# A change to a kernel

A Trainium2 kernel in Tile. Each change is traced through the code before it is run; then its result is given, and at the end why.

## The inputs

From the reference program:

~~~python
kernel_name = 'mk_conv_seq_d4_conv_nhwc128_d1afa3'
~~~

The reference program's inputs, by name, type and shape:

~~~text
x: float32 [4, 64, 64, 128]
L0_conv_qkv_w: float32 [128, 384]
L0_conv_qkv_b: float32 [384]
L0_conv_proj_w: float32 [128, 128]
L0_conv_proj_b: float32 [128]
L0_conv_rpb: float32 [4, 13, 13]
L0_conv_g1_w: float32 [128, 64]
L0_conv_g1_b: float32 [64]
L0_conv_g2_w: float32 [64, 1]
L0_conv_g2_b: float32 [1]
L1_conv_gn_scale: float32 [128]
L1_conv_gn_bias: float32 [128]
L1_conv_wq: float32 [128, 128]
L1_conv_bq: float32 [128]
L1_conv_wk: float32 [128, 128]
L1_conv_bk: float32 [128]
L1_conv_wv: float32 [128, 128]
L1_conv_bv: float32 [128]
L1_conv_wo: float32 [128, 128]
L1_conv_bo: float32 [128]
L2_conv_W_left: float32 [128, 128]
L2_conv_b_left: float32 [128]
L2_conv_W_right: float32 [128, 128]
L2_conv_b_right: float32 [128]
L2_conv_W_gate: float32 [128, 128]
L2_conv_b_gate: float32 [128]
L2_conv_W_eq: float32 [128, 128]
L2_conv_b_eq: float32 [128]
L2_conv_W_out: float32 [128, 128]
L2_conv_b_out: float32 [128]
L2_conv_ln_scale: float32 [128]
L2_conv_ln_bias: float32 [128]
L3_conv_Win: float32 [128, 512]
L3_conv_conv_w: float32 [256, 1, 3, 3]
L3_conv_conv_b: float32 [256]
L3_conv_Wxproj: float32 [256, 10]
L3_conv_dt_weight: float32 [4, 256, 8]
L3_conv_A_log: float32 [1024, 1]
L3_conv_D_param: float32 [1024]
L3_conv_dt_bias: float32 [1024]
L3_conv_gamma: float32 [256]
L3_conv_beta: float32 [256]
L3_conv_Wout: float32 [256, 128]
~~~

## The kernel

This version passes the check below. Parts that the changes do not touch are left out, as marked.

~~~python
from contextlib import ExitStack
import concourse.bass as bass
import concourse.tile as tile
from concourse import mybir
from concourse.masks import make_identity
from concourse._compat import with_exitstack
F32 = mybir.dt.float32
AF = mybir.ActivationFunctionType
ALU = mybir.AluOpType
AX = mybir.AxisListType
PSUM = bass.MemoryType.PSUM
DRAM = bass.MemoryType.DRAM
P = 128
B, H, W, C = 4, 64, 64, 128
L = H * W
NT = L // P
CH = 512
NCH = L // CH
HEADS, HD, KS = 4, 32, 7
NEG = -1.0e30
GH = 64
DI = 256
RANK = 8
NDBL = RANK + 2
MA = {}
MB = {}
COL = {}
ROW = {}
def _layout(into, parts):
    at = 0
    for name, n in parts:
        into[name] = (at, at + n)
        at += n
    return at
NMA = _layout(MA, [("qkv", 384), ("proj", 128), ("g1", GH), ("wq", 128), ("wk", 128), ("wv", 128), ("wo", 128),
                   ("left", 128), ("right", 128), ("gate", 128), ("eq", 128), ("out", 128), ("group", 128), ("cmask", 64)])
NMB = _layout(MB, [("win", 512), ("wout", 256), ("wx", 2 * NDBL)])
NCOL = _layout(COL, [("bq0", 1), ("bk0", 1), ("g1b", 1), ("g2w", 1), ("gn_s", 1), ("gn_b", 1), ("bq", 1), ("bk", 1),
                     ("b_left", 1), ("b_right", 1), ("b_gate", 1), ("b_eq", 1), ("ln_s", 1), ("ln_b", 1),
                     ("conv_b", 2), ("a_log", 8), ("d", 8), ("dt_b", 8), ("gamma", 2), ("beta", 2)])
NROW = _layout(ROW, [("bv0", 128), ("proj_b", 128), ("bv", 128), ("bo", 128), ("b_out", 128), ("g2b", 1)])
@with_exitstack
def conv_seq(ctx, tc, x, mata, matb, cols, rows, rpb, dtw, convw, sel, out):
# ... lines 44 to 46 left out
    dram = ctx.enter_context(tc.tile_pool(name="dram", bufs=1, space=DRAM))
    const = ctx.enter_context(tc.tile_pool(name="const", bufs=1))
    x3_d = [dram.tile([P, L], F32, name=f"x3_d{b}") for b in range(B)]
    ident = const.tile([P, P], F32, name="ident")
    make_identity(nc, ident)
    col = const.tile([P, NCOL], F32, name="col")
    nc.sync.dma_start(col, cols)
    def cl(name, i=0, n=1, p=P):
        a = COL[name][0] + i
        return col[0:p, a:a + n]
# ... lines 57 to 59 left out
def layers_0_to_2(ctx, tc, xf, mata, rows, rpb, ident, cl, dram, x3_d):
    nc = tc.nc
    wp = ctx.enter_context(tc.tile_pool(name="wa", bufs=1))
    big = ctx.enter_context(tc.tile_pool(name="big", bufs=1))
    tmp = ctx.enter_context(tc.tile_pool(name="tmp", bufs=2))
    sml = ctx.enter_context(tc.tile_pool(name="sml", bufs=3))
    psp = ctx.enter_context(tc.tile_pool(name="psA", bufs=1, space=PSUM))
    def ps_s(shape, name):
        return psp.tile(shape, F32, name=name, tag="s", bufs=4)
    def ps_t(shape, name):
        return psp.tile(shape, F32, name=name, tag="t", bufs=2)
    def ps_o(shape, name):
        return psp.tile(shape, F32, name=name, tag="o", bufs=2)
    ma = wp.tile([P, NMA], F32, name="ma")
    nc.sync.dma_start(ma, mata)
    row = wp.tile([P, NROW], F32, name="row")
    nc.scalar.dma_start(row, rows.partition_broadcast(P))
    def m(name, p=P):
        return ma[0:p, MA[name][0]:MA[name][1]]
    def rw(name, tiles=None):
        r = row[:, ROW[name][0]:ROW[name][1]]
        return r if tiles is None else r.unsqueeze(1).to_broadcast([P, tiles, r.shape[-1]])
    def ring(shape, name):
        return big.tile(shape, F32, name=name, tag="ring", bufs=5)
    def load_x(b):
        xt = ring([P, NT, C], f"x_{b}")
        src = xf[b].rearrange("(j p) c -> p j c", p=P)
        for g in range(4):
            nc.sync.dma_start(xt[:, 8 * g:8 * g + 8, :], src[:, 8 * g:8 * g + 8, :])
        return xt
    x_next = load_x(0)
    BR, BW = 2 * KS + 1, W + 12
    bt_d = dram.tile([HEADS, BR, W, BW], F32, name="bt_d")
    flat = bt_d.rearrange("h r q k -> (h r q k)")
    n_all = HEADS * BR * W * BW
    zero = tmp.tile([P, n_all // P // 24], F32, name="zero", tag="zero", bufs=1)
# ... lines 96 to 104 left out
    NJ = 2 * KS
    bias_e = wp.tile([P, HEADS, NJ, W], F32, name="bias_e")
    bias_g = wp.tile([P, HEADS, 8, W], F32, name="bias_g")
# ... lines 108 to 119 left out
    w_le = wp.tile([P, P], F32, name="w_le")
    nc.vector.tensor_tensor(w_le, m("left"), m("eq"), ALU.add)
    b_le = wp.tile([P, 1], F32, name="b_le")
    nc.vector.tensor_tensor(b_le, cl("b_left"), cl("b_eq"), ALU.add)
    b_rs = wp.tile([P, 1], F32, name="b_rs")
    nc.vector.tensor_scalar(b_rs, cl("b_right"), float(W), None, ALU.mult)
    ones = wp.tile([P, P], F32, name="ones")
    nc.vector.memset(ones, 1.0)
    wv_t = wp.tile([P, P], F32, name="wv_t")
    wvo = wp.tile([P, P], F32, name="wvo")
    vrow = wp.tile([P, C], F32, name="vrow")
    bqk = wp.tile([P, 2], F32, name="bqk")
    spread = wp.tile([P, 2, P], F32, name="spread")
# ... lines 133 to 150 left out
    def transpose_tiles(src, j0, dst, evac):
        pt = ps_t([P, 4, P], "pt")
        for k in range(4):
            nc.tensor.transpose(pt[:, k, :], src[:, j0 + k, :], ident)
        evac(dst, pt.rearrange("p k t -> p (k t)"))
    def window(i):
        if 2 <= i < NT - 2:
            return (2 * i - 3) * W, 512, lambda h: bias_g[:, h], [(0, i - 2 + k) for k in range(4)]
        if i < 2:
            j0, first, blocks = 6 - 2 * i, 0, [(1, k) for k in range(4)]
        else:
            first = H - KS
            j0, blocks = first - 2 * i + 6, [(0, NT - 4 + k) for k in range(4)]
        return first * W, KS * W, lambda h: bias_e[:, h, j0:j0 + KS, :], blocks
    def layer_0(b, xt):
        xT = ring([P, L], f"xT_{b}")
        qT = big.tile([P, L], F32, name=f"qT0_{b}", tag="qT")
        kT = big.tile([P, L], F32, name=f"kT0_{b}", tag="kT")
        v = big.tile([P, NT + 4, C], F32, name=f"v0_{b}", tag="v")
        graw = sml.tile([P, NT], F32, name="graw", tag="graw", bufs=1)
        gate = sml.tile([P, NT], F32, name="gate", tag="gate", bufs=1)
        q0, k0 = MA["qkv"][0], MA["qkv"][0] + C
        for n in range(NCH):
# ... lines 174 to 183 left out
            g1 = tmp.tile([GH, CH], F32, name="g1", tag="g1")
# ... lines 185 to 202 left out
        def bias_in(i):
            gb = tmp.tile([P, C], F32, name="gb", tag="gb")
            nc.gpsimd.tensor_scalar(gb, rw("proj_b"), gate[:, i:i + 1], 1.0, ALU.mult, ALU.mult)
            nc.gpsimd.tensor_tensor(xt[:, i, :], xt[:, i, :], gb, ALU.add)
        def pin(ins):
            return tc.keep_in_program_order(ins)
        pairs, tiles = {}, {}
        class Tile0:
            pass
        def score(i):
# ... lines 213 to 217 left out
            t.mx = sml.tile([P, HEADS], F32, name="mx0", tag="mx0", bufs=4)
            t.sm = sml.tile([P, HEADS], F32, name="sm0", tag="sm0", bufs=4)
# ... lines 220 to 232 left out
        def soften(i):
            t = tiles[i]
            for h in range(HEADS):
                pin(nc.scalar.activation(
                    t.pr[:, h], t.pr[:, h], AF.Exp, bias=t.mx[:, h:h + 1], accum_out=t.sm[:, h:h + 1]
                ))
        def normalise(i):
            t = tiles[i]
            pin(nc.vector.reciprocal(t.sm, t.sm))
            for h in range(HEADS):
                nc.gpsimd.tensor_scalar(t.pr[:, h], t.pr[:, h], t.sm[:, h:h + 1], 1.0, ALU.mult, ALU.mult)
        def by_key(i, heads, ev):
            t = tiles[i]
            if heads[0] == 0:
                t.prT = []
            for h in heads:
                pt = ps_t([P, 4, P], "pt0")
                for k in range(4):
                    n = min(P, t.nk - k * P)
                    pin(nc.tensor.transpose(pt[0:n, k, :], t.pr[:, h, k * P:k * P + n], ident))
                prT = tmp.tile([P, 4, P], F32, name="prT0", tag="c512", bufs=9)
                if t.nk == 512:
                    pin(ev(prT, pt))
                else:
                    pin(ev(prT[:, 0:3, :], pt[:, 0:3, :]))
                    pin(ev(prT[0:64, 3, :], pt[0:64, 3, :]))
                t.prT.append(prT)
        def value(i):
            t = tiles[i]
            po = ps_o([P, P], "po0")
            for k, (even, vt) in enumerate(t.blocks):
                n = min(P, t.nk - k * P)
                for h in range(HEADS):
                    hp = slice(HD * h, HD * h + HD)
                    pin(nc.tensor.matmul(
                        po[hp, :], lhsT=v[0:n, NT * even + vt, hp], rhs=t.prT[h][0:n, k, :],
                        start=(k == 0), stop=(k == 3),
                    ))
            t.oT = tmp.tile([P, P], F32, name="oT0", tag="oT")
            return pin(nc.scalar.copy(t.oT, po))
        def project(i):
            t = tiles.pop(i)
            pp = ps_o([P, C], "pp0")
            pin(nc.tensor.matmul(pp, lhsT=t.oT, rhs=m("proj"), start=True, stop=True))
            pin(nc.vector.scalar_tensor_tensor(xt[:, i, :], pp, gate[:, i:i + 1], xt[:, i, :], ALU.mult, ALU.add))
        for i in range(-3, NT + 2):
            if i + 3 < NT:
# ... lines 280 to 284 left out
            if 0 <= i < NT:
                by_key(i, (0, 1), nc.scalar.copy)
            if 0 <= i + 2 < NT:
                soften(i + 2)
# ... lines 289 to 292 left out
    def layer_1(b, xt):
        hT = ring([P, L], f"hT_{b}")
        st = sml.tile([P, NCH, 6], F32, name="st1", tag="st1", bufs=1)
        for n in range(NCH):
            cs = bass.ts(n, CH)
            transpose_tiles(xt, 4 * n, hT[:, cs], nc.scalar.copy)
            nc.vector.bn_stats(st[:, n, :], hT[:, cs])
        mv = sml.tile([P, 2], F32, name="mv1", tag="mv1", bufs=1)
        nc.vector.bn_aggr(mv, st)
        pm = ps_o([P, 1], "pm")
        nc.tensor.matmul(pm, lhsT=m("group"), rhs=mv[:, 0:1], start=True, stop=True)
        gm = sml.tile([P, 1], F32, name="gm", tag="gm", bufs=1)
        nc.vector.tensor_copy(gm, pm)
        dv = sml.tile([P, 1], F32, name="dv", tag="dv", bufs=1)
        nc.vector.tensor_tensor(dv, mv[:, 0:1], gm, ALU.subtract)
        vv = sml.tile([P, 1], F32, name="vv", tag="vv", bufs=1)
        nc.vector.scalar_tensor_tensor(vv, dv, dv, mv[:, 1:2], ALU.mult, ALU.add)
        pvar = ps_o([P, 1], "pvar")
        nc.tensor.matmul(pvar, lhsT=m("group"), rhs=vv, start=True, stop=True)
        sd = sml.tile([P, 1], F32, name="sd", tag="sd", bufs=1)
        nc.vector.tensor_scalar(sd, pvar, 1e-6, None, ALU.add)
        nc.scalar.activation(sd, sd, AF.Sqrt)
        ga = sml.tile([P, 1], F32, name="ga", tag="ga", bufs=1)
        nc.vector.reciprocal(ga, sd)
        nc.vector.tensor_tensor(ga, ga, cl("gn_s"), ALU.mult)
        qT = big.tile([P, L], F32, name=f"qT1_{b}", tag="qT")
        kT = big.tile([P, L], F32, name=f"kT1_{b}", tag="kT")
        v = big.tile([P, NT, C + 1], F32, name=f"v1_{b}", tag="v")
        nc.gpsimd.memset(v[:, :, C:C + 1], 1.0)
        for n in range(NCH):
            cs = bass.ts(n, CH)
            nc.vector.tensor_scalar(hT[:, cs], hT[:, cs], gm, ga, ALU.subtract, ALU.mult)
            pq = ps_s([P, CH], "pq1")
            nc.tensor.matmul(pq, lhsT=m("wq"), rhs=hT[:, cs], start=True, stop=True)
            nc.scalar.activation(qT[:, cs], pq, AF.Identity, bias=bqk[:, 0:1], scale=C ** -0.5)
            pk = ps_s([P, CH], "pk1")
            nc.tensor.matmul(pk, lhsT=m("wk"), rhs=hT[:, cs], start=True, stop=True)
            nc.scalar.activation(kT[:, cs], pk, AF.Identity, bias=bqk[:, 1:2])
            pv = ps_s([P, 4, C], "pv1")
            for k in range(4):
                nc.tensor.matmul(pv[:, k, :], lhsT=hT[:, bass.ts(4 * n + k, P)], rhs=wvo, start=True, stop=True)
            nc.vector.tensor_tensor(
                v[:, 4 * n:4 * n + 4, 0:C], pv, vrow.unsqueeze(1).to_broadcast([P, 4, C]), ALU.add
            )
        G = 4
        class Block:
            pass
        def start(i):
            k = Block()
            k.st = ring([P, NT, P], "st")
            k.mx = tmp.tile([P, 2 * G, P], F32, name="mx1", tag="mx1")
            return k
        def score(i, k, g):
            ps = ps_s([P, G, P], "sc1")
            for r in range(G):
                nc.tensor.matmul(
                    ps[:, r, :], lhsT=kT[:, bass.ts(G * g + r, P)], rhs=qT[:, bass.ts(i, P)], start=True, stop=True
                )
            nc.scalar.copy(k.st[:, G * g:G * g + G, :], ps)
            if g == 3:
                nc.vector.tensor_tensor(k.mx, k.st[:, 0:8, :], k.st[:, 8:16, :], ALU.max)
            elif g in (5, 7):
                nc.vector.tensor_tensor(k.mx, k.mx, k.st[:, 4 * g - 4:4 * g + 4, :], ALU.max)
        def soften(k):
# ... lines 357 to 359 left out
            pt = ps_t([P, P], "pt1")
            nc.tensor.transpose(pt, mx[:, 0, :], ident)
            nm = sml.tile([P, 1], F32, name="nm1", tag="nm1")
            nc.vector.tensor_reduce(nm, pt, AX.X, ALU.max, negate=True)
            dm = tmp.tile([P, P], F32, name="dm1", tag="dm1")
            nc.vector.tensor_scalar(dm, ident, nm, None, ALU.mult)
            pb = ps_t([P, P], "pb1")
            nc.tensor.matmul(pb, lhsT=ones, rhs=dm, start=True, stop=True)
            for h in range(2):
                part = k.st[:, 16 * h:16 * h + 16, :]
                nc.vector.tensor_tensor(part, part, pb.unsqueeze(1).to_broadcast([P, 16, P]), ALU.add)
                nc.scalar.activation(part, part, AF.Exp)
        def value(k, g):
            if g == 0:
                k.po = ps_o([P, C + 1], "po1")
            for j in range(G * g, G * g + G):
                nc.tensor.matmul(k.po, lhsT=k.st[:, j, :], rhs=v[:, j, :], start=(j == 0), stop=(j == NT - 1))
        def finish(i, k):
            ri = sml.tile([P, 1], F32, name="ri1", tag="ri1")
            nc.vector.reciprocal(ri, k.po[:, C:C + 1])
            nc.vector.scalar_tensor_tensor(xt[:, i, :], k.po[:, 0:C], ri, xt[:, i, :], ALU.mult, ALU.add)
        blocks = {}
        for i in range(NT + 2):
# ... lines 383 to 393 left out
    def layer_2(b, xt):
        mv = sml.tile([P, NT, 2], F32, name="mv2", tag="mv2", bufs=1)
        for n in range(NCH):
            xT = tmp.tile([P, CH], F32, name="x2T", tag="c512", bufs=9)
            transpose_tiles(xt, 4 * n, xT, nc.scalar.copy)
            rs = sml.tile([P, CH // W], F32, name="rs", tag="rs")
            nc.vector.tensor_reduce(rs, xT.rearrange("p (r w) -> p r w", w=W), AX.X, ALU.add)
            pr = ps_o([P, CH // W], "pr2")
            nc.tensor.matmul(pr, lhsT=m("right"), rhs=rs, start=True, stop=True)
            rt = sml.tile([P, CH // W], F32, name="rt", tag="rt")
            nc.vector.tensor_scalar(rt, pr, b_rs, None, ALU.add)
            pg = ps_s([P, CH], "pg2")
            nc.tensor.matmul(pg, lhsT=m("gate"), rhs=xT, start=True, stop=True)
            sg = tmp.tile([P, CH], F32, name="sg", tag="c512", bufs=9)
            nc.scalar.activation(sg, pg, AF.Sigmoid, bias=cl("b_gate"))
            pl = ps_s([P, CH], "pl2")
            nc.tensor.matmul(pl, lhsT=w_le, rhs=xT, start=True, stop=True)
            o1 = tmp.tile([P, CH], F32, name="o1", tag="c512", bufs=9)
            nc.vector.scalar_tensor_tensor(
                o1.rearrange("p (r w) -> p r w", w=W), pl.rearrange("p (r w) -> p r w", w=W), b_le,
                rt.unsqueeze(2).to_broadcast([P, CH // W, W]), ALU.add, ALU.mult,
            )
            nc.gpsimd.tensor_tensor(o1, o1, sg, ALU.mult)
            py = ps_s([P, 4, C], "py2")
            for k in range(4):
                nc.tensor.matmul(py[:, k, :], lhsT=o1[:, bass.ts(k, P)], rhs=m("out"), start=True, stop=True)
            xs = xt[:, 4 * n:4 * n + 4, :]
            nc.gpsimd.tensor_tensor(xs, xs, rw("b_out", 4), ALU.add)
            nc.vector.tensor_tensor(xs, py, xs, ALU.add)
            for k in range(4):
                st = sml.tile([P, 6], F32, name="st2", tag="st2")
                nc.vector.bn_stats(st, xt[:, 4 * n + k, :])
                nc.vector.bn_aggr(mv[:, 4 * n + k, :], st)
        rd = sml.tile([P, NT], F32, name="rd2", tag="rd2", bufs=1)
        nc.vector.tensor_scalar(rd, mv[:, :, 1], 1e-5, None, ALU.add)
        nc.scalar.activation(rd, rd, AF.Sqrt)
        nc.vector.reciprocal(rd, rd)
        for n in range(NCH):
            for j in range(4 * n, 4 * n + 4):
                nc.vector.tensor_scalar(
                    xt[:, j, :], xt[:, j, :], mv[:, j, 0:1], rd[:, j:j + 1], ALU.subtract, ALU.mult
                )
            x3 = tmp.tile([P, CH], F32, name="x3", tag="c512", bufs=9)
            transpose_tiles(
                xt, 4 * n, x3,
                lambda o, i: nc.vector.tensor_scalar(o, i, cl("ln_s"), cl("ln_b"), ALU.mult, ALU.add),
            )
            nc.sync.dma_start(x3_d[b][:, bass.ts(n, CH)], x3)
    for b in range(B):
        xt = x_next
# ... lines 444 to 448 left out
@with_exitstack
def layer_3(ctx, tc, of, matb, dtw, convw, sel, ident, cl, dram, x3_d):
    nc = tc.nc
    wp = ctx.enter_context(tc.tile_pool(name="wb", bufs=1))
    def stored(name):
        return [[dram.tile([P, L], F32, name=f"{name}{b}_{f}") for f in range(2)] for b in range(B)]
    ub_d, zf_d, y_d = stored("ub_d"), stored("zf_d"), [stored("yn_d"), stored("yt_d")]
    z_d = [dram.tile([P, L], F32, name=f"z_d{f}") for f in range(2)]
    bc_d = [[dram.tile([1, L], F32, name=f"bc_d{b}_{r}") for r in range(3)] for b in range(B)]
    mb = wp.tile([P, NMB], F32, name="mb")
    nc.sync.dma_start(mb, matb)
    win, wout, wx = (MB[k][0] for k in ("win", "wout", "wx"))
    dbl = wp.tile([P, L], F32, name="dbl")
    dt = wp.tile([P, DI], F32, name="dt")
    nc.sync.dma_start(dt, dtw)
    na = wp.tile([P, 2 * B], F32, name="na")
    nc.scalar.activation(na, cl("a_log", n=2 * B), AF.Exp)
    nc.vector.tensor_scalar(na, na, -1.0, None, ALU.mult)
    gw = wp.tile([P, 2, C], F32, name="gw")
    bw = wp.tile([P, C], F32, name="bw")
    eps = wp.tile([P, 1], F32, name="eps")
    nc.vector.memset(eps, 1e-5)
    def turned(t):
        return t.rearrange("p (i j) -> p j i", j=W)
    def at(t, order, lo, hi):
        t = t[:, ::-1] if order & 1 else t
        t = turned(t) if order & 2 else t.rearrange("p (i j) -> p i j", j=W)
        return t[:, lo // W:hi // W, :]
    def by_rows(t):
        return t.rearrange("p (i j) -> p i j", j=W)
    RC = CH // W
    taps_pe = [(0, 0), (0, -1), (0, 1)]
    taps_ve = [(-1, 0), (-1, -1), (-1, 1), (1, 0), (1, -1), (1, 1)]
    with tc.tile_pool(name="a", bufs=2) as ap, tc.tile_pool(name="psB", bufs=2, space=PSUM) as psp:
        for f in range(2):
            nc.vector.tensor_scalar(
                gw[:, f, :], mb[:, wout + C * f:wout + C * f + C], cl("gamma", f), None, ALU.mult
            )
        pb = psp.tile([P, C], F32, name="pb", tag="d")
        for f in range(2):
            bb = ap.tile([P, P], F32, name="bb", tag="bb", bufs=1)
            nc.vector.tensor_copy(bb, cl("beta", f).to_broadcast([P, P]))
            nc.tensor.matmul(pb, lhsT=bb, rhs=mb[:, wout + C * f:wout + C * f + C], start=(f == 0), stop=(f == 1))
        nc.vector.tensor_copy(bw, pb)
        share = ap.tile([P, P], F32, name="share", tag="bb", bufs=1)
        nc.vector.memset(share, 1.0 / DI)
        pg = psp.tile([P, C], F32, name="pg3", tag="d")
# ... lines 496 to 499 left out
        cw = ap.tile([P, 3, DI], F32, name="cw", tag="cw", bufs=1)
        nc.sync.dma_start(cw, convw[3:6].partition_broadcast(P))
        nc.vector.tensor_tensor(cw, cw, mb[:, win:win + DI].unsqueeze(1).to_broadcast([P, 3, DI]), ALU.mult)
        cc = ap.tile([P, 2, 9], F32, name="cc", tag="cc", bufs=1)
        for f in range(2):
            nc.scalar.dma_start(cc[:, f, :], convw[:, P * f:P * f + P].rearrange("t p -> p t"))
        zs = [ap.tile([P, L], F32, name=f"zs{f}", tag=f"zs{f}", bufs=1) for f in range(2)]
        xbs, us, bbs = {}, {}, {}
        def region(n, dy, dx):
            return max(0, -dy - RC * n), min(RC, H - dy - RC * n), max(0, -dx), min(W, W - dx)
        def project(b, n):
            if n == 0:
                xbs[b] = [ap.tile([P, H, W], F32, name=f"xb{f}", tag=f"xb{f}") for f in range(2)]
            x = ap.tile([P, RC, W], F32, name="x3T", tag="x3T", bufs=6)
            nc.sync.dma_start(x, by_rows(x3_d[b][:, bass.ts(n, CH)]))
            for f in range(2):
                pi = psp.tile([P, RC, W], F32, name="pi", tag="i")
                nc.tensor.matmul(pi, lhsT=mb[:, win + P * f:win + P * f + P], rhs=x, start=True, stop=True)
                nc.scalar.copy(xbs[b][f][:, RC * n:RC * n + RC, :], pi)
                pz = psp.tile([P, RC, W], F32, name="pz", tag="i")
                nc.tensor.matmul(pz, lhsT=mb[:, win + DI + P * f:win + DI + P * f + P], rhs=x, start=True, stop=True)
                zf = ap.tile([P, CH], F32, name="zf", tag="zf", bufs=3)
                nc.scalar.activation(by_rows(zf), pz, AF.Silu)
                nc.sync.dma_start(zf_d[b][f][:, bass.ts(n, CH)], zf)
            return x
        def convolve(b, n, x):
            pd = psp.tile([P, CH], F32, name="pd", tag="d")
            rows = slice(32 * b, 32 * b + NDBL)
            for f in range(2):
                xb = xbs[b][f]
                pc = psp.tile([P, RC, W], F32, name="pc", tag="c", bufs=4)
                for t, (dy, dx) in enumerate(taps_pe):
                    r0, r1, c0, c1 = region(n, dy, dx)
                    nc.tensor.matmul(
                        pc[:, r0:r1, c0:c1], lhsT=cw[:, 1 + dx, P * f:P * f + P],
                        rhs=x[:, r0:r1, c0 + dx:c1 + dx], start=(t == 0), stop=(t == 2),
                    )
                for dy, dx in taps_ve:
                    r0, r1, c0, c1 = region(n, dy, dx)
                    tap = 3 * (dy + 1) + dx + 1
                    nc.vector.scalar_tensor_tensor(
                        pc[:, r0:r1, c0:c1], xb[:, RC * n + r0 + dy:RC * n + r1 + dy, c0 + dx:c1 + dx],
                        cc[:, f, tap:tap + 1], pc[:, r0:r1, c0:c1], ALU.mult, ALU.add,
                    )
                u = us[b, n, f] = ap.tile([P, CH], F32, name="u", tag="u", bufs=20)
                nc.scalar.activation(u, pc.rearrange("p r w -> p (r w)"), AF.Silu, bias=cl("conv_b", f))
                d = cl("d", 2 * b + f)
                zv = at(zs[f], b, CH * n, CH * n + CH)
                if b == 0:
                    nc.scalar.activation(zv, by_rows(u), AF.Copy, scale=d)
                else:
                    du = ap.tile([P, CH], F32, name="du", tag="du")
                    nc.scalar.activation(du, u, AF.Copy, scale=d)
                    nc.gpsimd.tensor_tensor(zv, zv, by_rows(du), ALU.add)
                nc.tensor.matmul(
                    pd[rows, :], lhsT=mb[:, wx + NDBL * f:wx + NDBL * f + NDBL], rhs=u,
                    start=(f == 0), stop=(f == 1),
                )
            nc.vector.tensor_copy(dbl[rows, bass.ts(n, CH)], pd[rows, :])
            if n == NCH - 1:
                for r in range(2):
                    row = 32 * b + RANK + r
                    nc.sync.dma_start(bc_d[b][r], dbl[row:row + 1, :])
                nc.sync.dma_start(by_rows(bc_d[b][2])[0], turned(bc_d[b][1])[0])
                bbs[b] = ap.tile([P, L], F32, name="bb3", tag="bb3", bufs=1)
                nc.sync.dma_start(bbs[b], bc_d[b][0][0].partition_broadcast(P))
        def times_b(b, n, engine):
            cs = bass.ts(n, CH)
            for f in range(2):
                u = us.pop((b, n, f))
                engine.tensor_tensor(u, u, bbs[b][:, cs], ALU.mult)
                nc.sync.dma_start(ub_d[b][f][:, cs], u)
        chunks = [(b, n) for b in range(B) for n in range(NCH)]
        xs = {0: project(0, 0)}
        for j, (b, n) in enumerate(chunks):
            if j + 1 < len(chunks):
                xs[j + 1] = project(*chunks[j + 1])
            convolve(b, n, xs.pop(j))
            if b > 0:
                times_b(b - 1, n, nc.gpsimd)
        for n in range(NCH):
            times_b(B - 1, n, nc.vector if n & 1 else nc.gpsimd)
        for f in range(2):
            nc.sync.dma_start(z_d[f], zs[f])
    SC = 2 * CH
    NSC = L // SC
    with tc.tile_pool(name="y", bufs=1) as yp, tc.tile_pool(name="s", bufs=2) as sp, tc.tile_pool(
            name="psC", bufs=2, space=PSUM) as psp:
        def load_ub(f, k):
            ub = yp.tile([P, L], F32, name="ub", tag="ub", bufs=2)
            for g in range(2):
                half = bass.ts(g, L // 2)
                nc.sync.dma_start(ub[:, half], ub_d[k][f][:, half])
            return ub
        def load_c(k, t):
            cb = yp.tile([P, L], F32, name="cb", tag="cb", bufs=2)
            nc.sync.dma_start(cb, bc_d[k][1 + t][0].partition_broadcast(P))
            return cb
        def pairs():
            fks = [(f, k) for f in range(2) for k in range(B)]
            ub, cb = load_ub(0, 0), load_c(0, 0)
            for j, (f, k) in enumerate(fks):
                after = fks[j + 1] if j + 1 < len(fks) else None
                cs = [cb, load_c(k, 1)]
                ub_after = load_ub(*after) if after else None
                for p in range(2):
                    if p and after:
                        cb = load_c(after[1], 0)
                    for n in (reversed(range(NSC)) if k & 1 else range(NSC)):
                        yield [(f, k, 2 * p + j, n, ub, cs[p]) for j in range(2)]
                ub = ub_after
        def act(ins):
            return tc.keep_in_program_order(ins)
        def deltas(pair):
            pdt = psp.tile([P, 2, 2, CH], F32, name="pdt", tag="dt", bufs=1)
            for g in range(2):
                for j, (f, k, b, n, _, _) in enumerate(pair):
                    o, g0 = 32 * b, SC * n + CH * g
                    nc.tensor.matmul(
                        pdt[:, j, g, :], lhsT=dt[o:o + RANK, P * f:P * f + P],
                        rhs=at(dbl[o:o + RANK, :], k & 2, g0, g0 + CH), start=True, stop=True,
                    )
            parts = []
            for j, (f, k, b, n, ub, _) in enumerate(pair):
                kf = 2 * k + f
                de = sp.tile([P, SC], F32, name="de", tag="de", bufs=5)
                act(nc.scalar.activation(de, pdt[:, j].rearrange("p g t -> p (g t)"), AF.Softplus, bias=cl("dt_b", kf)))
                inp = sp.tile([P, SC], F32, name="inp", tag="inp", bufs=3)
                nc.gpsimd.tensor_tensor(
                    by_rows(inp), by_rows(de), at(ub, b ^ (k & 1), SC * n, SC * n + SC), ALU.mult
                )
                parts.append((de, inp))
            return parts
        def decay(step, de):
            f, k = step[0:2]
            h = psp.tile([P, SC], F32, name="h", tag="h")
            act(nc.scalar.activation(h, de, AF.Exp, scale=na[:, 2 * k + f:2 * k + f + 1]))
            return h
        ys, ends = {}, {}
        def back(f, k, b, n, ub, cb, inp, h):
            order = b ^ (k & 1)
            lo, hi = SC * n, SC * (n + 1)
            first, last = (NSC - 1, 0) if k & 1 else (0, NSC - 1)
            way = slice(None, None, -1) if k & 1 else slice(None)
            prev = 0.0 if n == first else ends[b]
            nc.vector.tensor_tensor_scan(h[:, way], h[:, way], inp[:, way], prev, ALU.mult, ALU.add)
            if n != last:
                ends[b] = sp.tile([P, 1], F32, name="end", tag="end", bufs=4)
                nc.vector.tensor_copy(ends[b], h[:, 0:1] if k & 1 else h[:, SC - 1:SC])
            c = (cb[:, ::-1] if order & 1 else cb)[:, lo:hi]
            if not k & 1 and n == first:
                ys[b] = yp.tile([P, L], F32, name="y", tag="y", bufs=4)
            y = ys[b][:, lo:hi]
            if k & 1:
                yo = sp.tile([P, SC], F32, name="yo", tag="yo")
                nc.vector.tensor_tensor(yo, h, c, ALU.mult)
                nc.gpsimd.tensor_tensor(y, y, yo, ALU.add)
                if n == last:
                    nc.sync.dma_start(y_d[k >> 1][b][f], ys[b])
            elif (b ^ k) & 2:
                nc.vector.tensor_tensor(y, h, c, ALU.mult)
            else:
                zi = sp.tile([P, SC], F32, name="zi", tag="zi")
                nc.sync.dma_start(zi, z_d[f][:, bass.ts(NSC - 1 - n if b & 1 else n, SC)])
                nc.vector.tensor_tensor(h, h, c, ALU.mult)
                nc.vector.tensor_tensor(y, h, zi[:, ::-1] if b & 1 else zi, ALU.add)
        todo = pairs()
        pair = next(todo)
        parts = deltas(pair)
        while pair:
            after = next(todo, None)
            coming = deltas(after) if after else None
            hs = [decay(step, de) for step, (de, _) in zip(pair, parts)]
            for step, (_, inp), h in zip(pair, parts, hs):
                back(*step, inp, h)
            pair, parts = after, coming
    with tc.tile_pool(name="o", bufs=2) as op, tc.tile_pool(name="psD", bufs=2, space=PSUM) as psp:
        for b in range(B):
            yt = op.tile([P, 2, L], F32, name="yt", tag="yt")
            for f in range(2):
                nc.sync.dma_start(yt[:, f, :], y_d[1][b][f])
            for n in range(NCH):
                cs = bass.ts(n, CH)
                yc = op.tile([P, 2, CH], F32, name="yc", tag="yc", bufs=4)
                zc = op.tile([P, 2, CH], F32, name="zc", tag="zc", bufs=4)
                for f in range(2):
                    nc.sync.dma_start(yc[:, f, :], y_d[0][b][f][:, cs])
                    nc.scalar.dma_start(zc[:, f, :], zf_d[b][f][:, cs])
                    yr = by_rows(yc[:, f, :])
                    nc.gpsimd.tensor_tensor(yr, yr, at(yt[:, f, :], 2, CH * n, CH * n + CH), ALU.add)
                nc.vector.tensor_tensor(yc, yc, zc, ALU.mult)
                py = psp.tile([P, 4, DI], F32, name="py", tag="y")
                mv = op.tile([P, 4, 2], F32, name="mv3", tag="mv3", bufs=3)
                po = psp.tile([P, 4, C], F32, name="po3", tag="o")
                for k in range(4):
                    ts = bass.ts(k, P)
                    for f in range(2):
                        nc.tensor.transpose(py[:, k, P * f:P * f + P], yc[:, f, ts], ident)
                    st = op.tile([P, 6], F32, name="st3", tag="st3", bufs=3)
                    nc.vector.bn_stats(st, py[:, k, :])
                    nc.vector.bn_aggr(mv[:, k, :], st)
                    for f in range(2):
                        nc.tensor.matmul(po[:, k, :], lhsT=yc[:, f, ts], rhs=gw[:, f, :], start=(f == 0), stop=(f == 1))
                rd = op.tile([P, 4], F32, name="rd3", tag="rd3", bufs=3)
                nc.scalar.activation(rd, mv[:, :, 1], AF.Sqrt, bias=eps)
                nc.vector.reciprocal(rd, rd)
                ot = op.tile([P, 4, C], F32, name="ot", tag="ot", bufs=3)
                for k in range(4):
                    nc.scalar.activation(ot[:, k, :], po[:, k, :], AF.Copy, scale=rd[:, k:k + 1])
                nc.gpsimd.tensor_tensor(ot, ot, bw.unsqueeze(1).to_broadcast([P, 4, C]), ALU.add)
                nc.sync.dma_start(of[b, CH * n:CH * n + CH, :].rearrange("(k p) c -> p k c", p=P), ot)
def packed(v):
    import numpy as np
    def put(n, parts, where):
        a = np.zeros((P, n), np.float32)
        for name, value in parts.items():
            value = value.reshape(value.shape[0], -1)
            a[0:value.shape[0], where[name][0]:where[name][1]] = value
        return a
    def halves(a):
        return a.reshape(-1, P).T
    group = np.kron(np.eye(32), np.full((4, 4), 0.25)).astype(np.float32)
    qc, kc = np.arange(W)[:, None], np.arange(W)[None, :]
    start = np.clip(qc - KS // 2, 0, W - KS)
    cmask = np.where((kc >= start) & (kc < start + KS), 0.0, NEG).astype(np.float32)
# ... lines 725 to 733 left out
    matb = put(NMB, {
        "win": L3("Win"),
        "wout": L3("Wout").reshape(2, P, C).transpose(1, 0, 2),
        "wx": L3("Wxproj").reshape(2, P, NDBL).transpose(1, 0, 2),
    }, MB)
    cols = put(NCOL, {
        "bq0": halves(L0("qkv_b"))[:, 0:1], "bk0": halves(L0("qkv_b"))[:, 1:2],
        "g1b": L0("g1_b")[:, None], "g2w": L0("g2_w"),
        "gn_s": halves(L1("gn_scale")), "gn_b": halves(L1("gn_bias")), "bq": halves(L1("bq")), "bk": halves(L1("bk")),
        "b_left": halves(L2("b_left")), "b_right": halves(L2("b_right")), "b_gate": halves(L2("b_gate")),
# ... lines 744 to 748 left out
    dtw[:, 0:RANK] = L3("dt_weight").transpose(0, 2, 1)
    rows = np.zeros((NROW,), np.float32)
    for name, value in {
        "bv0": L0("qkv_b")[2 * C:], "proj_b": L0("proj_b"), "bv": L1("bv"), "bo": L1("bo"),
        "b_out": L2("b_out"), "g2b": L0("g2_b"),
    }.items():
        rows[ROW[name][0]:ROW[name][1]] = value
    arrays = {
        "x": v["x"], "mata": mata, "matb": matb, "cols": cols, "rows": rows,
        "rpb": L0("rpb"), "dtw": dtw.reshape(P, DI),
        "convw": L3("conv_w").reshape(DI, 9).T, "sel": sel.reshape(P, 2, P),
    }
    return {k: np.ascontiguousarray(a) for k, a in arrays.items()}
def kernel(**inputs):
    import numpy as np
    import concourse.bacc as bacc
    from concourse.bass_utils import run_bass_kernel_spmd
    arrays = packed({k: np.asarray(a) for k, a in inputs.items()})
    nc = bacc.Bacc("TRN2", target_bir_lowering=False, num_devices=1)
    args = {
        k: nc.dram_tensor(f"in_{k}", a.shape, mybir.dt.from_np(a.dtype), kind="ExternalInput").ap()
        for k, a in arrays.items()
    }
    out = nc.dram_tensor("out", (B, H, W, C), F32, kind="ExternalOutput").ap()
    with tile.TileContext(nc) as tc:
        conv_seq(tc, **args, out=out)
    r = run_bass_kernel_spmd(nc, [{f"in_{k}": a for k, a in arrays.items()}], core_ids=[0])
    return r.results[0]["out"]
~~~

## The check

Each version is built for the chip and then run in the instruction-level simulator with its race detector on. The run must end, and the outputs must be finite and agree with the reference within bounds. A version can fail by a data race, a semaphore race, a deadlock, NaN or inf, wrong values, a read of memory that it has not written, or a refusal by the build. The simulator fills memory that was never written with NaN and refuses most reads of bytes that still belong to an earlier tile. Tile gives a tile its slot at its first write; tiles of one tag take their slots in the order in which the code first writes them, while other ready work may be reordered; a deadlock over slots is found when the kernel is built.

## Change 1, to the kernel above

~~~diff
--- before.py
+++ after.py
@@ -449,7 +449,9 @@
 @with_exitstack
 def layer_3(ctx, tc, of, matb, dtw, convw, sel, ident, cl, dram, x3_d):
     nc = tc.nc
-    wp = ctx.enter_context(tc.tile_pool(name="wb", bufs=1))
+    def pool(name, bufs=1, **kw):
+        return tc.tile_pool(name=name, bufs=bufs, reuse_waits="tile", **kw)
+    wp = ctx.enter_context(pool("wb"))
     def stored(name):
         return [[dram.tile([P, L], F32, name=f"{name}{b}_{f}") for f in range(2)] for b in range(B)]
     ub_d, zf_d, y_d = stored("ub_d"), stored("zf_d"), [stored("yn_d"), stored("yt_d")]
@@ -468,6 +470,13 @@
     bw = wp.tile([P, C], F32, name="bw")
     eps = wp.tile([P, 1], F32, name="eps")
     nc.vector.memset(eps, 1e-5)
+    ub_s, cb_s = [wp.tile([P, L], F32, name="ub_0")], [wp.tile([P, L], F32, name="cb_0")]
+    def load_ub(tile, f, k):
+        for g in range(2):
+            half = bass.ts(g, L // 2)
+            nc.sync.dma_start(tile[:, half], ub_d[k][f][:, half])
+    def load_c(tile, k, t):
+        nc.sync.dma_start(tile, bc_d[k][1 + t][0].partition_broadcast(P))
     def turned(t):
         return t.rearrange("p (i j) -> p j i", j=W)
     def at(t, order, lo, hi):
@@ -479,7 +488,8 @@
     RC = CH // W
     taps_pe = [(0, 0), (0, -1), (0, 1)]
     taps_ve = [(-1, 0), (-1, -1), (-1, 1), (1, 0), (1, -1), (1, 1)]
-    with tc.tile_pool(name="a", bufs=2) as ap, tc.tile_pool(name="psB", bufs=2, space=PSUM) as psp:
+    with pool("a", 2) as ap, pool("psB", 2, space=PSUM) as psp:
+        zs = [ap.tile([P, L], F32, name=f"zs{f}", tag=f"zs{f}", bufs=1) for f in range(2)]
         for f in range(2):
             nc.vector.tensor_scalar(
                 gw[:, f, :], mb[:, wout + C * f:wout + C * f + C], cl("gamma", f), None, ALU.mult
@@ -503,30 +513,26 @@
         cc = ap.tile([P, 2, 9], F32, name="cc", tag="cc", bufs=1)
         for f in range(2):
             nc.scalar.dma_start(cc[:, f, :], convw[:, P * f:P * f + P].rearrange("t p -> p t"))
-        zs = [ap.tile([P, L], F32, name=f"zs{f}", tag=f"zs{f}", bufs=1) for f in range(2)]
-        xbs, us, bbs = {}, {}, {}
+        xbs = [ap.tile([P, H, W], F32, name=f"xb{f}", tag=f"xb{f}", bufs=1) for f in range(2)]
+        us, bbs = {}, {}
         def region(n, dy, dx):
             return max(0, -dy - RC * n), min(RC, H - dy - RC * n), max(0, -dx), min(W, W - dx)
         def project(b, n):
-            if n == 0:
-                xbs[b] = [ap.tile([P, H, W], F32, name=f"xb{f}", tag=f"xb{f}") for f in range(2)]
             x = ap.tile([P, RC, W], F32, name="x3T", tag="x3T", bufs=6)
             nc.sync.dma_start(x, by_rows(x3_d[b][:, bass.ts(n, CH)]))
             for f in range(2):
                 pi = psp.tile([P, RC, W], F32, name="pi", tag="i")
                 nc.tensor.matmul(pi, lhsT=mb[:, win + P * f:win + P * f + P], rhs=x, start=True, stop=True)
-                nc.scalar.copy(xbs[b][f][:, RC * n:RC * n + RC, :], pi)
+                nc.scalar.copy(xbs[f][:, RC * n:RC * n + RC, :], pi)
                 pz = psp.tile([P, RC, W], F32, name="pz", tag="i")
                 nc.tensor.matmul(pz, lhsT=mb[:, win + DI + P * f:win + DI + P * f + P], rhs=x, start=True, stop=True)
-                zf = ap.tile([P, CH], F32, name="zf", tag="zf", bufs=3)
+                zf = ap.tile([P, CH], F32, name="zf", tag="zf", bufs=4)
                 nc.scalar.activation(by_rows(zf), pz, AF.Silu)
-                nc.sync.dma_start(zf_d[b][f][:, bass.ts(n, CH)], zf)
+                nc.scalar.dma_start(zf_d[b][f][:, bass.ts(n, CH)], zf)
             return x
         def convolve(b, n, x):
-            pd = psp.tile([P, CH], F32, name="pd", tag="d")
-            rows = slice(32 * b, 32 * b + NDBL)
             for f in range(2):
-                xb = xbs[b][f]
+                xb = xbs[f]
                 pc = psp.tile([P, RC, W], F32, name="pc", tag="c", bufs=4)
                 for t, (dy, dx) in enumerate(taps_pe):
                     r0, r1, c0, c1 = region(n, dy, dx)
@@ -551,11 +557,18 @@
                     du = ap.tile([P, CH], F32, name="du", tag="du")
                     nc.scalar.activation(du, u, AF.Copy, scale=d)
                     nc.gpsimd.tensor_tensor(zv, zv, by_rows(du), ALU.add)
-                nc.tensor.matmul(
-                    pd[rows, :], lhsT=mb[:, wx + NDBL * f:wx + NDBL * f + NDBL], rhs=u,
-                    start=(f == 0), stop=(f == 1),
-                )
-            nc.vector.tensor_copy(dbl[rows, bass.ts(n, CH)], pd[rows, :])
+            if n % 4 == 3:
+                pd = psp.tile([P, CH], F32, name="pd", tag="d")
+                for f in range(2):
+                    for g in range(4):
+                        nc.tensor.matmul(
+                            pd[32 * g:32 * g + NDBL, :], lhsT=mb[:, wx + NDBL * f:wx + NDBL * f + NDBL],
+                            rhs=us[b, n - 3 + g, f], start=(f == 0), stop=(f == 1),
+                        )
+                for g in range(4):
+                    nc.scalar.copy(
+                        dbl[32 * b:32 * b + NDBL, bass.ts(n - 3 + g, CH)], pd[32 * g:32 * g + NDBL, :]
+                    )
             if n == NCH - 1:
                 for r in range(2):
                     row = 32 * b + RANK + r
@@ -577,37 +590,35 @@
             convolve(b, n, xs.pop(j))
             if b > 0:
                 times_b(b - 1, n, nc.gpsimd)
+            if (b, n) == (1, NCH - 1):
+                load_ub(ub_s[0], 0, 0)
+                load_c(cb_s[0], 0, 0)
         for n in range(NCH):
             times_b(B - 1, n, nc.vector if n & 1 else nc.gpsimd)
         for f in range(2):
             nc.sync.dma_start(z_d[f], zs[f])
     SC = 2 * CH
     NSC = L // SC
-    with tc.tile_pool(name="y", bufs=1) as yp, tc.tile_pool(name="s", bufs=2) as sp, tc.tile_pool(
-            name="psC", bufs=2, space=PSUM) as psp:
-        def load_ub(f, k):
-            ub = yp.tile([P, L], F32, name="ub", tag="ub", bufs=2)
-            for g in range(2):
-                half = bass.ts(g, L // 2)
-                nc.sync.dma_start(ub[:, half], ub_d[k][f][:, half])
-            return ub
-        def load_c(k, t):
-            cb = yp.tile([P, L], F32, name="cb", tag="cb", bufs=2)
-            nc.sync.dma_start(cb, bc_d[k][1 + t][0].partition_broadcast(P))
-            return cb
+    yp = ctx.enter_context(pool("y"))
+    ub_s.append(yp.tile([P, L], F32, name="ub_1"))
+    cb_s.append(yp.tile([P, L], F32, name="cb_1"))
+    ys = [yp.tile([P, L], F32, name=f"y{b}") for b in reversed(range(B))][::-1]
+    with pool("s", 2) as sp, pool("psC", 2, space=PSUM) as psp:
         def pairs():
             fks = [(f, k) for f in range(2) for k in range(B)]
-            ub, cb = load_ub(0, 0), load_c(0, 0)
             for j, (f, k) in enumerate(fks):
                 after = fks[j + 1] if j + 1 < len(fks) else None
-                cs = [cb, load_c(k, 1)]
-                ub_after = load_ub(*after) if after else None
                 for p in range(2):
-                    if p and after:
-                        cb = load_c(after[1], 0)
+                    loads = []
+                    if p == 0:
+                        loads.append((load_c, cb_s[1], k, 1))
+                        if after:
+                            loads.append((load_ub, ub_s[(j + 1) % 2], *after))
+                    elif after:
+                        loads.append((load_c, cb_s[0], after[1], 0))
                     for n in (reversed(range(NSC)) if k & 1 else range(NSC)):
-                        yield [(f, k, 2 * p + j, n, ub, cs[p]) for j in range(2)]
-                ub = ub_after
+                        yield loads, [(f, k, 2 * p + q, n, ub_s[j % 2], cb_s[p]) for q in range(2)]
+                        loads = []
         def act(ins):
             return tc.keep_in_program_order(ins)
         def deltas(pair):
@@ -624,7 +635,7 @@
                 kf = 2 * k + f
                 de = sp.tile([P, SC], F32, name="de", tag="de", bufs=5)
                 act(nc.scalar.activation(de, pdt[:, j].rearrange("p g t -> p (g t)"), AF.Softplus, bias=cl("dt_b", kf)))
-                inp = sp.tile([P, SC], F32, name="inp", tag="inp", bufs=3)
+                inp = sp.tile([P, SC], F32, name="inp", tag="inp", bufs=4)
                 nc.gpsimd.tensor_tensor(
                     by_rows(inp), by_rows(de), at(ub, b ^ (k & 1), SC * n, SC * n + SC), ALU.mult
                 )
@@ -635,7 +646,7 @@
             h = psp.tile([P, SC], F32, name="h", tag="h")
             act(nc.scalar.activation(h, de, AF.Exp, scale=na[:, 2 * k + f:2 * k + f + 1]))
             return h
-        ys, ends = {}, {}
+        ends = {}
         def back(f, k, b, n, ub, cb, inp, h):
             order = b ^ (k & 1)
             lo, hi = SC * n, SC * (n + 1)
@@ -647,14 +658,12 @@
                 ends[b] = sp.tile([P, 1], F32, name="end", tag="end", bufs=4)
                 nc.vector.tensor_copy(ends[b], h[:, 0:1] if k & 1 else h[:, SC - 1:SC])
             c = (cb[:, ::-1] if order & 1 else cb)[:, lo:hi]
-            if not k & 1 and n == first:
-                ys[b] = yp.tile([P, L], F32, name="y", tag="y", bufs=4)
             y = ys[b][:, lo:hi]
             if k & 1:
-                yo = sp.tile([P, SC], F32, name="yo", tag="yo")
+                yo = sp.tile([P, SC], F32, name="yo", tag="yo", bufs=3)
                 nc.vector.tensor_tensor(yo, h, c, ALU.mult)
                 nc.gpsimd.tensor_tensor(y, y, yo, ALU.add)
-                if n == last:
+                if n == last and (f, k) != (1, 3):
                     nc.sync.dma_start(y_d[k >> 1][b][f], ys[b])
             elif (b ^ k) & 2:
                 nc.vector.tensor_tensor(y, h, c, ALU.mult)
@@ -663,31 +672,37 @@
                 nc.sync.dma_start(zi, z_d[f][:, bass.ts(NSC - 1 - n if b & 1 else n, SC)])
                 nc.vector.tensor_tensor(h, h, c, ALU.mult)
                 nc.vector.tensor_tensor(y, h, zi[:, ::-1] if b & 1 else zi, ALU.add)
-        todo = pairs()
-        pair = next(todo)
-        parts = deltas(pair)
-        while pair:
-            after = next(todo, None)
-            coming = deltas(after) if after else None
+        todo = list(pairs())
+        parts = deltas(todo[0][1])
+        for (loads, pair), after in zip(todo, todo[1:] + [None]):
+            for load, *args in loads:
+                load(*args)
+            coming = deltas(after[1]) if after else None
             hs = [decay(step, de) for step, (de, _) in zip(pair, parts)]
             for step, (_, inp), h in zip(pair, parts, hs):
                 back(*step, inp, h)
-            pair, parts = after, coming
-    with tc.tile_pool(name="o", bufs=2) as op, tc.tile_pool(name="psD", bufs=2, space=PSUM) as psp:
+            parts = coming
+    with pool("o", 2) as op, pool("psD", 2, space=PSUM) as psp:
+        yts = [ub_s[0], cb_s[0], ub_s[1], cb_s[1]]
         for b in range(B):
-            yt = op.tile([P, 2, L], F32, name="yt", tag="yt")
-            for f in range(2):
-                nc.sync.dma_start(yt[:, f, :], y_d[1][b][f])
+            for g in range(2):
+                half = bass.ts(g, L // 2)
+                nc.sync.dma_start(yts[b][:, half], y_d[1][b][0][:, half])
+        for b in range(B):
             for n in range(NCH):
                 cs = bass.ts(n, CH)
                 yc = op.tile([P, 2, CH], F32, name="yc", tag="yc", bufs=4)
                 zc = op.tile([P, 2, CH], F32, name="zc", tag="zc", bufs=4)
                 for f in range(2):
                     nc.sync.dma_start(yc[:, f, :], y_d[0][b][f][:, cs])
-                    nc.scalar.dma_start(zc[:, f, :], zf_d[b][f][:, cs])
-                    yr = by_rows(yc[:, f, :])
-                    nc.gpsimd.tensor_tensor(yr, yr, at(yt[:, f, :], 2, CH * n, CH * n + CH), ALU.add)
-                nc.vector.tensor_tensor(yc, yc, zc, ALU.mult)
+                    nc.sync.dma_start(zc[:, f, :], zf_d[b][f][:, cs])
+                ysum = psp.tile([P, RC, W], F32, name="ysum", tag="s")
+                nc.tensor.matmul(ysum, lhsT=ident, rhs=by_rows(yc[:, 0, :]), start=True, stop=False)
+                nc.tensor.matmul(ysum, lhsT=ident, rhs=at(yts[b], 2, CH * n, CH * n + CH), start=False, stop=True)
+                nc.vector.tensor_tensor(yc[:, 0, :], ysum.rearrange("p r w -> p (r w)"), zc[:, 0, :], ALU.mult)
+                yr = by_rows(yc[:, 1, :])
+                nc.gpsimd.tensor_tensor(yr, yr, at(ys[b], 2, CH * n, CH * n + CH), ALU.add)
+                nc.vector.tensor_tensor(yc[:, 1, :], yc[:, 1, :], zc[:, 1, :], ALU.mult)
                 py = psp.tile([P, 4, DI], F32, name="py", tag="y")
                 mv = op.tile([P, 4, 2], F32, name="mv3", tag="mv3", bufs=3)
                 po = psp.tile([P, 4, C], F32, name="po3", tag="o")
~~~

### Trace

1. Hunks in order.
- `pool()` adds `reuse_waits="tile"` to all layer_3 pools.
- `ub_0`, `cb_0` [P, L] move into `wp`; `load_ub`, `load_c` take a tile.
- `zs` is declared earlier.
- `xbs` becomes one tile per f for all batches; `zf` bufs 4, stored from the scalar queue.
- `pd` is computed once per four chunks, in four quadrants.
- `load_ub(ub_s[0],0,0)` and `load_c(cb_s[0],0,0)` are issued after chunk (1,7).
- `yp` stays open, holding `ub_1`, `cb_1`, `y0..y3`; `pairs()` yields load lists.
- `inp` bufs 4, `yo` bufs 3; the store for (f,k)=(1,3) is dropped.
- The main loop issues `loads` before `deltas(after[1])`.
- Output stage: `yts` reuse the ub/cb tiles, new PSUM tag "s", f=1 reads `ys[b]`.

2. Does the shared `xbs` lose rows that are still needed? The printed loop runs `xs[j + 1] = project(*chunks[j + 1])` before `convolve(b, n, xs.pop(j))`. RC = 512/64 = 8. At j=0, project(0,1) writes rows 8..15; convolve(0,0) with dy=1 reads rows 1..8, all written. At j=7, project(1,0) overwrites rows 0..7, then convolve(0,7) reads: dy=-1 gives r0=max(0,1-56)=0, rows 55..62; dy=1 gives r1=min(8,64-1-56)=7, rows 57..63. Neither touches 0..7. At j=8, project(1,1) writes 8..15 and convolve(1,0) reads 0..8, all batch 1. A middle trip (2,4) reads 31..40, written by project(2,3..5), while rows of batch 1 survive only from 48 up. Every read gets its own batch.

3. Do the four `pd` groups clear each other's bits? Group g writes partitions 32g..32g+9 of one bank, order f=0 g=0..3 with `start`, then f=1. The Trainium skill, PSUM — Partial Sum Buffer, states that a first matmul clears the bank only over the quadrants it writes, and that groups in different quadrants are independent. M=10 covers one quadrant each. All have K=128, so they are column tiles, not row tiles. The sums hold.

4. `us[b, n - 3 + g, f]` must still be unmultiplied: `times_b(b - 1, n)` pops only the previous batch, so batch b's entries are intact at n=3 and n=7. Tag "u" with 20 slots: 16 live from batch b-1, plus 2 per convolve, minus 2 per `times_b`; peak 18.

5. `nc.scalar.copy(dbl[32b:32b+10], pd[32g:32g+10])` has input and output on different start partitions, both multiples of 32. The Trainium skill, SBUF — State Buffer, describes each operand as its own start address with one shared channel count, which encodes this. Whether the builder accepts it is not printed. The `bc_d` stores at n=7 follow these copies in the code.

6. Early loads. After (1,7), `times_b(0, 0..7)` have all been issued, so `ub_d[0][0]` is complete; `bc_d[0][1]` was written at (0,7). Both loads read written DRAM.

7. cb sequence. Steps per j: p=0 n×4, p=1 n×4. `cb` is read only in `back`. At step 0, `load_c(cb_s[1], k, 1)` follows the previous j's last p=1 `back` in program order and precedes step 4's reads. At step 4, `load_c(cb_s[0], after[1], 0)` follows step 3's `back`. Each overwrite comes after the last reader.

8. ub sequence. `ub` is read only in `deltas`, one step ahead. At j step 0, the load targets `ub_s[(j+1)%2]`, last used by j-1; its last step's `deltas` was issued at j-1 step 6. The first read for j+1 is `deltas(after[1])` at j step 7, after the load. For j=0, `deltas(todo[0][1])` reads `ub_s[0]` from step 6 above. For j=7, `after` is None and `ub_s[1]` holds (1,3), loaded at j=6. Renaming the inner index to `q` keeps `j % 2` the outer j.

9. `ys` as four fixed tiles. k=0 writes `ys[b]` whole, k=1 adds and stores to `y_d[0][b][f]`, k=2 rewrites, k=3 stores to `y_d[1][b][f]`. Same-tile write-after-read against the store is tracked by Tile. At (1,3) nothing is stored; the output stage reads `y_d[1][b][0]` only, and takes f=1 from `ys[b]`, whose pool is still open through `ctx`. `y_d[1][b][1]` is never read.

10. `yts[b]` receives `y_d[1][b][0]`, stored at j=3, into four distinct tiles whose last scan reads precede the loads. f=0 result: yc0 + turned(yt) through two identity matmuls in one group, times `zc[:,0]`; f=1: gpsimd add then multiply. This matches the old (yc+yt)·zc. `at(yts[b],2,…)` is [P,8,64] with element steps 1 and 64 inside the partition, 512 columns, one bank. The vector multiply takes one PSUM input; the gpsimd add touches SBUF only.

11. PSUM banks. psD: `py` [P,4,256] fp32 is 4096 bytes, 2 banks ×2 = 4; `po3` 1×2; `ysum` 1×2; total 8, exactly full. psB: d 2, i 2, c 4 = 8. psC: `pdt` 8 KiB = 4 banks, `h` 2×2 = 4. All fit.

12. SBUF in phase a, bytes per partition. const: ident 512, col 44×4=176. wp: mb 788×4=3152, dbl 16384, dt 1024, na 32, gw 1024, bw 512, eps 4, ub_0 and cb_0 32768; sum 54900. ap: zs 32768, bb 512, cw 3072, cc 72, xb 32768, x3T 12288, zf 8192, u 40960, du 4096, bb3 16384; sum 151112. Total 206700 against about 208 KiB = 212992, leaving roughly 6 KiB. Relative to before: +32768, −32768 (xb from two bufs to one), +2048. Lines 44–46, 57–59 and 496–499 are left out and may add tiles.

13. SBUF in the scan phase: 688 + 54900 + yp 6×16384=98304 + sp (de 20480, inp 16384, yo 12288, zi 8192, end 16 = 57360) = 211252. The margin to about 212,800 is about 1,500 bytes. Before: ub 2, cb 2, y 4 also made eight 16 KiB tiles, so growth is 8192 (inp +4096, yo +4096). Padding small tiles to 32 bytes adds about 170 (col, mb, eps, four `end`); it still fits. The Trainium skill, SBUF — State Buffer, gives the 208 KiB only approximately, so this is tight.

14. Output phase: 688 + 54900 + 98304 + op (yc 16384, zc 16384, ot 6144, small tiles under 500) ≈ 193300, with room.

15. Slot cycles. `inp`: 2 current plus 2 coming live, now 4 slots; `de` 4 live of 5. `zf` stores on the scalar queue depend only on the preceding Silu. `pd` is now written and evacuated inside one call. For these tags no slot waits on a later release. What `reuse_waits="tile"` does is not printed.

16. Weighing. No printed line yields a certain fault. Possible ones, in order met: a build refusal from the narrow margin of step 13 or the partition-shifted copy of step 5; then a race if the new pool option weakens reuse waits. The riskiest new access is project(b+1,0) overwriting `xbs` rows 0..7 before convolve(b,7), closed by `region`, which confines that convolve to rows 55..63. The version is expected to pass.

Verdict before the run: it passes the check (chance of passing: 66 in 100).

### Result

The version passed the check. It also gave the right result on a Trainium2 chip.

## Why change 1 passed

A near version produced NaN or inf:

~~~text
NonfiniteError: ub_d0_0_26899 has 65536 nan elements, 25%
~~~

From that version to this one:

~~~diff
--- before.py
+++ after.py
@@ -577,7 +577,4 @@
                 bbs[b] = ap.tile([P, L], F32, name="bb3", tag="bb3", bufs=1)
                 nc.sync.dma_start(bbs[b], bc_d[b][0][0].partition_broadcast(P))
-                if b == 1:
-                    load_ub(ub_s[0], 0, 0)
-                    load_c(cb_s[0], 0, 0)
         def times_b(b, n, engine):
             cs = bass.ts(n, CH)
@@ -594,4 +591,7 @@
             if b > 0:
                 times_b(b - 1, n, nc.gpsimd)
+            if (b, n) == (1, NCH - 1):
+                load_ub(ub_s[0], 0, 0)
+                load_c(cb_s[0], 0, 0)
         for n in range(NCH):
             times_b(B - 1, n, nc.vector if n & 1 else nc.gpsimd)
@@ -609,12 +609,15 @@
             for j, (f, k) in enumerate(fks):
                 after = fks[j + 1] if j + 1 < len(fks) else None
-                load_c(cb_s[1], k, 1)
-                if after:
-                    load_ub(ub_s[(j + 1) % 2], *after)
                 for p in range(2):
-                    if p and after:
-                        load_c(cb_s[0], after[1], 0)
+                    loads = []
+                    if p == 0:
+                        loads.append((load_c, cb_s[1], k, 1))
+                        if after:
+                            loads.append((load_ub, ub_s[(j + 1) % 2], *after))
+                    elif after:
+                        loads.append((load_c, cb_s[0], after[1], 0))
                     for n in (reversed(range(NSC)) if k & 1 else range(NSC)):
-                        yield [(f, k, 2 * p + q, n, ub_s[j % 2], cb_s[p]) for q in range(2)]
+                        yield loads, [(f, k, 2 * p + q, n, ub_s[j % 2], cb_s[p]) for q in range(2)]
+                        loads = []
         def act(ins):
             return tc.keep_in_program_order(ins)
@@ -670,14 +673,14 @@
                 nc.vector.tensor_tensor(h, h, c, ALU.mult)
                 nc.vector.tensor_tensor(y, h, zi[:, ::-1] if b & 1 else zi, ALU.add)
-        todo = pairs()
-        pair = next(todo)
-        parts = deltas(pair)
-        while pair:
-            after = next(todo, None)
-            coming = deltas(after) if after else None
+        todo = list(pairs())
+        parts = deltas(todo[0][1])
+        for (loads, pair), after in zip(todo, todo[1:] + [None]):
+            for load, *args in loads:
+                load(*args)
+            coming = deltas(after[1]) if after else None
             hs = [decay(step, de) for step, (de, _) in zip(pair, parts)]
             for step, (_, inp), h in zip(pair, parts, hs):
                 back(*step, inp, h)
-            pair, parts = after, coming
+            parts = coming
     with pool("o", 2) as op, pool("psD", 2, space=PSUM) as psp:
         yts = [ub_s[0], cb_s[0], ub_s[1], cb_s[1]]
~~~

The riskiest place is the early load of `ub_d[0][0]`. Tile's dependency tracking follows tile access history in code order, so a load sees only the stores written before it.

Chunk n of `ub_d[0][0]` is stored by `times_b(0, n)`, which runs after `convolve(1, n)`. The passing version puts `if (b, n) == (1, NCH - 1): load_ub(ub_s[0], 0, 0)` below `times_b(b - 1, n, nc.gpsimd)`, so all eight chunks are stored first.

The near version issued that load under `if b == 1:` inside `convolve(1, 7)`, before `times_b(0, 7)`. The message fits: `load_ub` reads halves of 128×2048 = 262144 elements, and 25% of that is 65536 = 128×512, one chunk, which by the code is chunk 7.

The load lists close a second fault, not run separately. In the near version `next(todo, None)` ran the generator one step ahead. `load_c(cb_s[0], after[1], 0)` then came before the last p=0 `back`, and `load_c(cb_s[1], k, 1)` before the previous last p=1 `back`. Those calls would read the next `cb` and give wrong values. The original kernel was protected because each `load_c` took a fresh tile of tag "cb". Here `for load, *args in loads:` issues each overwrite after the last reader.

The trace in hindsight. Step 6 decided it: `times_b(0, 0..7)` precede the early loads. Step 7 closed the `cb_s` overwrite order. Step 16 ranked the shared `xbs` as riskiest, but the near version failed at the access of step 6.

The totals recount correctly: 206700 and 211252 bytes, margin about 1,500, peak 18 of 20 `u` slots.

The result settles the open doubts. The build accepted the SBUF total, the partition-shifted copy of step 5 and `reuse_waits="tile"`, and the race detector found nothing. The chip run confirms the four-quadrant `pd` for these inputs. Step 12 rested partly on left-out lines and step 15 on an unprinted option; both said so.

To carry over. When a load from a DRAM scratch tile is moved earlier, list every store into that tile and confirm that the last one precedes the load in the code. When rotating tiles become fixed tiles, place each reload after the last reader of the old contents, counting a generator that runs one step ahead.
